# A change to a kernel

A Trainium2 kernel in Tile for eight cores. Each change is traced through the code before it is run; then its result is given, and at the end why.

## The inputs

From the reference program:

~~~python
kernel_name = 'mk_flamingo_gated_d2_seqx_r8_06e8e5'
~~~

The reference program's inputs, by name, type and shape, before any split over the cores:

~~~text
x: bfloat16 [32, 128, 128]
ctx_1024: bfloat16 [32, 128, 128]
g_xattn: bfloat16 [2]
g_ffn: bfloat16 [2]
L0_xattn_Wq: bfloat16 [128, 128]
L0_xattn_bq: bfloat16 [128]
L0_xattn_Wk: bfloat16 [128, 128]
L0_xattn_bk: bfloat16 [128]
L0_xattn_Wv: bfloat16 [128, 128]
L0_xattn_bv: bfloat16 [128]
L0_xattn_Wo: bfloat16 [128, 128]
L0_xattn_bo: bfloat16 [128]
L0_ffn_Wg: bfloat16 [128, 8]
L0_ffn_W1: bfloat16 [8, 128, 256]
L0_ffn_W2: bfloat16 [8, 256, 128]
L1_xattn_Wq: bfloat16 [128, 128]
L1_xattn_Wkv: bfloat16 [128, 256]
L1_ffn_gate_w: bfloat16 [8, 128]
L1_ffn_w1: bfloat16 [8, 128, 512]
L1_ffn_b1: bfloat16 [8, 512]
L1_ffn_w2: bfloat16 [8, 512, 128]
L1_ffn_b2: bfloat16 [8, 128]
~~~

## The kernel

This version passes the check below.

~~~python
import numpy as np
import ml_dtypes
import concourse.bass as bass
import concourse.tile as tile
from concourse import mybir
from concourse.kernels.custom_comms.mesh import (
    tile_mesh_allgather_device,
    tile_mesh_alltoall_device,
)
BF = mybir.dt.bfloat16
F16 = mybir.dt.float16
F32 = mybir.dt.float32
I32 = mybir.dt.int32
U32 = mybir.dt.uint32
ACT = mybir.ActivationFunctionType
ALU = mybir.AluOpType
AX = mybir.AxisListType
NB = 4
P = 128
H = 16
E = 8
CAP = 512
KEY_SHIFT = 10
STEPS = (61200, 3600, 212, 13, 1, 0)
NS = len(STEPS) - 1
SAFE = 60.0
EXP_SET = "natural_log_exp_and_others"
USE_IF = True
IF_ENGINES = (mybir.EngineType.PE, mybir.EngineType.DVE, mybir.EngineType.Activation)
Y0_DVE = (3, 4, 5)
DG_POOL = (3, 6)
SPLIT = 2
TOK_GROUPS = ((0, 2), (2, 4))
GROUPS = [list(range(8))]
def input_shard_spec():
    return {"x": (("core_a", "core_b", "hbm"), None, None),
            "ctx_1024": (("core_a", "core_b", "hbm"), None, None)}
def _consts():
    p = np.arange(P)
    a = {"ident": np.eye(P)}
    b = {"cent": np.eye(P) - 1.0 / P,
         "mask16": (p[:, None] // 8 == np.arange(16)[None, :])}
    q = p % 64
    hs = np.zeros((P, 8))
    for h in range(8):
        hs[:, h] = (q < 32) & (p // 64 * 4 + q // 8 == h)
    b["hsel"] = hs
    f = {"ident32": np.eye(P)}
    m = np.zeros((P, 4))
    for j in range(4):
        m[:, j] = np.where(q < 32, q // 8 == j, (q < 36) & (q - 32 == j))
    f["mask"] = m
    f["ksel"] = ((q >= 32) * 1.0)[:, None]
    w = (p // 8 + 1.0)[:, None]
    f["thr0"] = w * STEPS[0]
    f["dw"] = np.concatenate([w * (STEPS[i + 1] - STEPS[i]) for i in range(NS)], 1)
    f["pre0"] = w * STEPS[1]
    f["steps"] = np.concatenate([np.full((P, 17), STEPS[i]) for i in range(NS)], 1)
    def pack(d, dt):
        off, cols, o = {}, [], 0
        for k, v in d.items():
            v = np.asarray(v, np.float64)
            off[k] = (o, o + v.shape[1])
            o += v.shape[1]
            cols.append(v)
        return np.ascontiguousarray(np.concatenate(cols, 1).astype(dt)), off
    return pack(a, ml_dtypes.bfloat16), pack(b, ml_dtypes.bfloat16), pack(f, np.float32)
def kernel(tc, ins, outs):
    nc = tc.nc
    out = outs[0]
    consts = []
    for n, (arr, off) in enumerate(_consts()):
        consts.append((nc.inline_tensor(arr, name=f"const{n}"), list(arr.shape), off))
    from contextlib import ExitStack
    st = ExitStack()
    with st:
        cp = st.enter_context(tc.sbuf_pool(name="cp", bufs=1))
        st.enter_context(tc.manual_schedule(engines={mybir.EngineType.Activation, mybir.EngineType.PE, mybir.EngineType.DVE, mybir.EngineType.Pool}))
        wk = st.enter_context(tc.sbuf_pool(name="wk", bufs=2))
        ps_s = st.enter_context(tc.psum_pool(name="ps_s", bufs=2))
        ps_a = st.enter_context(tc.psum_pool(name="ps_a", bufs=4))
        def T(shape, dt, name):
            return cp.tile(shape, dt, name=name)
        def W(shape, dt, name, bufs=2):
            return wk.tile(shape, dt, name=name, bufs=bufs)
        def PS(shape, dt, name):
            return ps_a.tile(shape, dt, name=name, tag="a")
        def BS(b):
            return slice(b * P, (b + 1) * P)
        ct = [T(s, F32 if i == 2 else BF, f"ct{i}") for i, (_, s, _) in enumerate(consts)]
        def C(i, k):
            o = consts[i][2][k]
            return ct[i][:, o[0]:o[1]]
        x_sb = T([P, NB, P], BF, "x_sb")
        ctx_sb = T([P, NB, P], BF, "ctx_sb")
        w4 = T([P, 4, P], BF, "w4")
        names4 = ("L0_xattn_Wq", "L0_xattn_Wk", "L0_xattn_Wv", "L0_xattn_Wo")
        brow = T([1, 2, 2, 2, 64], BF, "brow")
        nc.vector.memset(brow[:, 0], 0.0)
        nc.vector.memset(brow[:, 1], 1.0)
        wq0p = T([P, 2, 2, 64], BF, "wq0p")
        wk0p = T([P, 2, 2, 64], BF, "wk0p")
        wq1p = T([P, 2, 2, 64], BF, "wq1p")
        wk1p = T([P, 2, 2, 64], BF, "wk1p")
        for t in (wq0p, wk0p, wq1p, wk1p):
            nc.gpsimd.memset(t[:], 0.0)
        nc.sync.dma_start(out=x_sb[:], in_=ins["x"][:, :, :].rearrange("b p d -> p b d"))
        nc.scalar.dma_start(out=ctx_sb[:], in_=ins["ctx_1024"][:, :, :].rearrange("b p d -> p b d"))
        nc.scalar.dma_start(out=ct[0][:], in_=consts[0][0][:, :])
        nc.scalar.preload_act_table_set(EXP_SET)
        nc.sync.dma_start(out=w4[:, 1, :], in_=ins[names4[1]][:, :])
        nc.sync.dma_start(out=w4[:, 0, :], in_=ins[names4[0]][:, :])
        nc.sync.dma_start(out=ct[2][:], in_=consts[2][0][:, :])
        for i, k in ((1, "L0_xattn_bk"), (0, "L0_xattn_bq")):
            nc.sync.dma_start(out=brow[:, i].rearrange("o a s r -> o (a s) r")[:, :, 0:32],
                              in_=ins[k][:].rearrange("(o a r) -> o a r", o=1, a=4))
        nc.sync.dma_start(out=w4[:, 2, :], in_=ins[names4[2]][:, :])
        nc.sync.dma_start(out=w4[:, 3, :], in_=ins[names4[3]][:, :])
        nc.sync.dma_start(out=ct[1][:], in_=consts[1][0][:, :])
        g4 = T([P, 4], BF, "g4")
        nc.sync.dma_start(out=g4[:, 0:2], in_=ins["g_xattn"][:].rearrange("(o d) -> o d", o=1).broadcast_to([P, 2]))
        nc.sync.dma_start(out=g4[:, 2:4], in_=ins["g_ffn"][:].rearrange("(o d) -> o d", o=1).broadcast_to([P, 2]))
        bvo = T([P, 2], BF, "bvo")
        nc.sync.dma_start(out=bvo[:, 0:1], in_=ins["L0_xattn_bv"][:].rearrange("(p o) -> p o", o=1))
        nc.sync.dma_start(out=bvo[:, 1:2], in_=ins["L0_xattn_bo"][:].rearrange("(p o) -> p o", o=1))
        bo_r = T([1, P], BF, "bo_r")
        nc.sync.dma_start(out=bo_r[:], in_=ins["L0_xattn_bo"][:].rearrange("(o d) -> o d", o=1))
        wg0 = T([P, E], BF, "wg0")
        nc.sync.dma_start(out=wg0[:], in_=ins["L0_ffn_Wg"][:, :])
        w1_0 = T([P, E, 256], BF, "w1_0")
        nc.sync.dma_start(out=w1_0[:], in_=ins["L0_ffn_W1"][:, :, :].rearrange("e d f -> d e f"))
        w2_0 = T([P, E, 2, P], BF, "w2_0")
        nc.sync.dma_start(out=w2_0[:], in_=ins["L0_ffn_W2"][:, :, :].rearrange("e (p c) d -> p e c d", c=2))
        wq1 = T([P, P], BF, "wq1")
        nc.sync.dma_start(out=wq1[:], in_=ins["L1_xattn_Wq"][:, :])
        wkv1 = T([P, 2 * P], BF, "wkv1")
        nc.sync.dma_start(out=wkv1[:], in_=ins["L1_xattn_Wkv"][:, :])
        gw_sb = T([E, P], BF, "gw_sb")
        nc.sync.dma_start(out=gw_sb[:], in_=ins["L1_ffn_gate_w"][:, :])
        b2_sb = T([E, P], BF, "b2_sb")
        nc.sync.dma_start(out=b2_sb[:], in_=ins["L1_ffn_b2"][:, :])
        w1_1 = T([P, E, 512], BF, "w1_1")
        nc.sync.dma_start(out=w1_1[:], in_=ins["L1_ffn_w1"][:, :, :].rearrange("e d f -> d e f"))
        w1_r = T([P, E, 512], BF, "w1_r")
        nc.sync.dma_start(out=w1_r[:], in_=ins["L1_ffn_w1"][:, P - 1:P, :].rearrange("e d f -> d e f").broadcast_to([P, E, 512]))
        w2_1 = T([P, E, 4, P], BF, "w2_1")
        nc.sync.dma_start(out=w2_1[:], in_=ins["L1_ffn_w2"][:, :, :].rearrange("e (p c) d -> p e c d", c=4))
        ident = C(0, "ident")
        ident32 = C(2, "ident32")
        ones_r = T([1, P], BF, "ones_r")
        nc.vector.memset(ones_r[:], 1.0)
        mhalf = T([P, NB, 1], F32, "mhalf")
        nc.gpsimd.memset(mhalf[:], -0.5)
        eps = T([P, 1], F32, "eps")
        nc.vector.memset(eps[:], 1e-5)
        eidx = T([P, NB, E], U32, "eidx")
        for e in range(E):
            nc.gpsimd.memset(eidx[:, :, e:e + 1], E - 1 - e)
        ident8 = T([P, P, E], BF, "ident8")
        nc.gpsimd.tensor_copy(ident8[:], ident.unsqueeze(2).to_broadcast([P, P, E]))
        mex = T([P, 2, P], BF, "mex")
        nc.gpsimd.memset(mex[:], 0.0)
        xn_d = T([P, NB, P], BF, "xn_d")
        nc.gpsimd.memset(xn_d[:, :, P - 1:P], 1.0)
        class LN:
            def __init__(self, xs, name, raw=None):
                self.xs, self.raw, self.name = xs, raw, name
                self.mv = T([P, NB, 2], F32, "mv" + name)
                self.rstd = T([P, NB, 1], F32, "rstd" + name)
                self.xt = T([P, NB, P], BF, "xt" + name)
                self.xns, self.pl, self.st, self.nm, self.nb = {}, {}, {}, {}, {}
                if raw is not None:
                    self.pr = T([P, NB, E], F32, "pr" + name)
                    self.ex = T([P, NB, E], F32, "ex" + name)
            def stats_only(self, b):
                stt = W([P, 6], F32, "stt", bufs=4)
                nc.vector.bn_stats(stt[:], self.xs[:, b, :])
                nc.vector.bn_aggr(self.mv[:, b, :], stt[:])
            def bn(self, b):
                self.st[b] = W([P, 6], F32, "stt", bufs=4)
                nc.vector.bn_stats(self.st[b][:], self.xs[:, b, :])
            def aggr(self, b):
                nc.vector.bn_aggr(self.mv[:, b, :], self.st[b][:])
            def stats(self, bs):
                for b in bs:
                    self.bn(b)
                for b in bs:
                    self.aggr(b)
            def rstds(self, r, act=False):
                if not act:
                    nc.gpsimd.tensor_scalar(self.rstd[:, r], self.mv[:, r, 1:2], 1e-5, None, ALU.add)
                    nc.gpsimd.tensor_tensor(self.rstd[:, r], self.rstd[:, r], mhalf[:, r], ALU.pow)
                    return
                nc.scalar.activation(self.rstd[:, r], self.mv[:, r, 1:2], ACT.Ln, bias=eps[:, 0:1])
                nc.scalar.activation(self.rstd[:, r], self.rstd[:, r], ACT.Exp, scale=-0.5)
            def negmax(self, r, pl):
                self.pl[r.start] = pl
                nm = W([P, r.stop - r.start, 1], F32, "nm")
                self.nm[r.start] = nm
                nc.vector.tensor_reduce(nm[:], pl, axis=AX.X, op=ALU.max, negate=True)
            def nbias(self, r):
                nb = W([P, r.stop - r.start, 1], F32, "nb")
                self.nb[r.start] = nb
                nc.vector.tensor_tensor(nb[:], self.nm[r.start][:], self.rstd[:, r], ALU.mult)
            def softmax_a(self, r):
                for b in range(r.start, r.stop):
                    i = b - r.start
                    nc.scalar.activation(self.ex[:, b], self.pl[r.start][:, i], ACT.Exp, bias=self.nb[r.start][:, i], scale=self.rstd[:, b])
            def softmax_b(self, r):
                n = r.stop - r.start
                ex = self.ex[:, r]
                rs = W([P, n, 1], F32, "rs")
                nc.vector.tensor_reduce(rs[:], ex, axis=AX.X, op=ALU.add)
                yield
                nc.vector.reciprocal(rs[:], rs[:])
                yield
                nc.vector.tensor_tensor(self.pr[:, r], ex, rs[:].to_broadcast([P, n, E]), ALU.mult)
            def xn(self, b):
                self.xns[b] = W([P, P], BF, "xn", bufs=4)
                nc.vector.tensor_scalar(self.xns[b][:], self.xs[:, b, :], self.mv[:, b, 0:1], self.rstd[:, b, :], ALU.subtract, ALU.mult)
            def xn_t(self, b, pt):
                nc.tensor.transpose(pt, self.xns[b][:], ident)
        def kproj(wkp, bias, hf, kb, dve=False):
            pk = PS([P, 512], F32, "pk")
            nc.tensor.matmul(pk[:], lhsT=wkp[:, hf].rearrange("p s r -> p (s r)"), rhs=ctxT[:], start=True, stop=True)
            if dve:
                nc.vector.tensor_scalar(kb[:, hf, :], pk[:], bias, None, ALU.add)
            else:
                nc.scalar.activation(kb[:, hf, :], pk[:], ACT.Identity, bias=bias)
        def kmask(kt, hf, kb, js=range(4)):
            for j in js:
                nc.vector.tensor_scalar(kt[:, hf, j, :], kb[:, hf, :], C(2, "mask")[:, j:j + 1], None, ALU.mult)
        def vproj(wv, v):
            pv = PS([P, NB, P], F32, "pv")
            for b in range(NB):
                nc.tensor.matmul(pv[:, b, :], lhsT=ctxT[:, BS(b)], rhs=wv, start=True, stop=True)
            return lambda: nc.vector.tensor_copy(v[:].rearrange("p b h e -> p (b h) e")[:, :, 0:8], pv[:].rearrange("p b (h e) -> p (b h) e", e=8))
        vs = [T([P, NB, H, 9], BF, f"v{i}") for i in range(2)]
        for v in vs:
            nc.gpsimd.memset(v[:, :, :, 8:9], 1.0)
        sqs = {}
        def square(src, name):
            sqs[name] = W([P, 2, 512], BF, "sq")
            for hf in range(2):
                nc.gpsimd.tensor_tensor(sqs[name][:, hf], src[:, hf], src[:, hf], ALU.mult)
        def square_b(src, name, b0, b1):
            if name not in sqs:
                sqs[name] = W([P, 2, 512], BF, "sq")
            c = slice(b0 * P, b1 * P)
            nc.gpsimd.tensor_tensor(sqs[name][:, :, c], src[:, :, c], src[:, :, c], ALU.mult)
        def sqmax_a(name, pn, now=True):
            sq = sqs[name]
            for hf in range(2):
                for b in range(NB):
                    nc.tensor.matmul(pn[:, hf * NB + b, :], lhsT=sq[:, hf, BS(b)], rhs=C(1, "hsel"), start=True, stop=True)
            mm = T([P, 1], F32, "sqm" + name)
            def rest():
                nc.vector.tensor_reduce(mm[:], pn.rearrange("p a h -> p (a h)"), axis=AX.X, op=ALU.max)
                return mm
            return rest() if now else rest
        def sqmax_b(mm, name, pm, now=True):
            nc.tensor.transpose(pm, mm[:], ident32)
            mx = T([1, 1], F32, "sqx" + name)
            def rest():
                nc.vector.tensor_reduce(mx[:], pm, axis=AX.X, op=ALU.max)
                return mx
            return rest() if now else rest
        class Attn:
            def __init__(self, ln, wqp, bq, kt, v, scale, name, split=False):
                self.split = split
                self.ln, self.wqp, self.bq, self.kt, self.v, self.scale = ln, wqp, bq, kt, v, scale
                self.qt = T([P, 2, 512], BF, "qt" + name)
                self.flag = T([1, 1], I32, "flag" + name)
                self.name = name
                self.sT, self.pT, self.bankA, self.o, self.banks = {}, {}, {}, {}, {}
            def q(self, b, pq):
                for hf in range(2):
                    nc.tensor.matmul(pq[:, hf, :], lhsT=self.wqp[:, hf].rearrange("p s r -> p (s r)"), rhs=self.ln.xt[:, b, :], start=True, stop=True)
                nc.scalar.activation(self.qt[:, :, BS(b)], pq, ACT.Copy)
            def q_all(self, hf, dve=False):
                pq = PS([P, 512], F32, "pqa")
                nc.tensor.matmul(pq[:], lhsT=self.wqp[:, hf].rearrange("p s r -> p (s r)"), rhs=self.ln.xt[:].rearrange("p b t -> p (b t)"), start=True, stop=True)
                if dve:
                    nc.vector.tensor_scalar(self.qt[:, hf, :], pq[:], self.bq[:, hf:hf + 1], None, ALU.add)
                else:
                    nc.scalar.activation(self.qt[:, hf, :], pq[:], ACT.Identity, bias=self.bq[:, hf:hf + 1])
            def check(self, qmx, kmx):
                ok = W([1, 1], F32, "ok")
                nc.vector.tensor_tensor(ok[:], qmx[:], kmx[:], ALU.mult)
                nc.vector.tensor_scalar(self.flag[:], ok[:], (SAFE / self.scale) ** 2, None, ALU.is_gt)
            def unit(self, u):
                return (u // 2, u % 2) if self.split else (u // 4 * 2 + u % 2, u // 2 % 2)
            def redo(self, b, reuse=True):
                qt, kt = self.qt, self.kt
                if True:
                    for hf in range(2):
                        sm = ps_s.tile([P, 2, 4, P], F32, name="sm", tag="s")
                        for s in range(2):
                            rs = slice(64 * s, 64 * s + 32)
                            nc.tensor.matmul(sm[:, s], lhsT=qt[rs, hf, BS(b)], rhs=kt[rs, hf, :, BS(b)], start=True, stop=True)
                        nc.vector.tensor_reduce(mex[:, hf].rearrange("p (s r) -> p s r", s=2)[:, :, 32:36], sm[:], axis=AX.X, op=ALU.max, negate=True)
                    pm = ps_s.tile([P, 2, P], BF, name="pm", tag="s")
                    for hf in range(2):
                        nc.tensor.transpose(pm[:, hf, :], mex[:, hf, :], ident)
                    for s in range(2):
                        nc.vector.tensor_copy(qt[64 * s + 32:64 * s + 36, :, BS(b)], pm[64 * s + 32:64 * s + 36, :, :])
                for u in (v for v in range(8) if self.unit(v)[0] == b):
                    self.S(u)
                    self.exp(u)
                    self.av(u, reuse)
            def S(self, u):
                b, hf = self.unit(u)
                sT = ps_s.tile([P, 2, 4, P], F32, name="sT", tag="s")
                self.sT[u] = sT
                for j in range(4):
                    for s in range(2):
                        rs = slice(64 * s, 64 * s + 64)
                        nc.tensor.matmul(sT[:, s, j, :], lhsT=self.kt[rs, hf, j, BS(b)], rhs=self.qt[rs, hf, BS(b)], start=True, stop=True)
            def exp(self, u):
                pT = W([P, 8, P], BF, "pT", bufs=4)
                self.pT[u] = pT
                nc.scalar.activation(pT[:], self.sT[u][:].rearrange("p s j q -> p (s j) q"), ACT.Exp, scale=self.scale)
            def av(self, u, reuse=False):
                b, hf = self.unit(u)
                if not reuse and (u % 4 == 0 or (self.split and u == 6)):
                    self.alloc(b)
                po = self.po(b)
                for h in range(8):
                    nc.tensor.matmul(po[:, hf * 8 + h, :], lhsT=self.pT[u][:, h, :], rhs=self.v[:, b, hf * 8 + h, :], start=True, stop=True)
            def alloc(self, b):
                self.bankA[b // 2] = self.banks[b] = PS([P, 512], F32, "bankA")
                if not self.split or b == 0:
                    self.banks[b + 1] = self.banks[b]
            def po(self, b):
                i = 0 if self.split and b >= 2 else b % 2
                return self.banks[b][:, 144 * i:144 * i + 144].rearrange("p (h e) -> p h e", e=9)
            def norm(self, g):
                po = self.bankA[g][:, 0:288].rearrange("p (h e) -> p h e", e=9)
                rc = W([P, 2 * H, 1], F32, "rc")
                nc.vector.reciprocal(rc[:], po[:, :, 8:9])
                o = W([P, 2 * H, 8], BF if self.name == "0" else F32, "o" + self.name)
                nc.vector.tensor_tensor(o[:], po[:, :, 0:8], rc[:].to_broadcast([P, 2 * H, 8]), ALU.mult)
                self.o[g] = o[:].rearrange("p (b h) e -> p b (h e)", b=2)
            def norm1(self, b):
                po = self.po(b)
                rc = W([P, H, 1], F32, "rc1")
                nc.vector.reciprocal(rc[:], po[:, :, 8:9])
                o = W([P, H, 8], F32, "o1b")
                nc.vector.tensor_tensor(o[:], po[:, :, 0:8], rc[:].to_broadcast([P, H, 8]), ALU.mult)
                return o[:].rearrange("p h e -> p (h e)")
        def tiebroken(pr, name):
            k = T([P, NB, E], F32, "tb" + name)
            nc.vector.tensor_scalar(k[:].bitcast(U32), pr[:].bitcast(U32), 0xFFFFFFF8, None, ALU.bitwise_and)
            nc.vector.tensor_tensor(k[:].bitcast(U32), k[:].bitcast(U32), eidx[:], ALU.bitwise_or)
            return k
        lnA = LN(x_sb, "a")
        lnA.stats(range(NB))
        lnA.rstds(slice(0, NB), True)
        pc = PS([P, NB, P], BF, "ptc")
        for b in range(NB):
            nc.tensor.transpose(pc[:, b, :], ctx_sb[:, b, :], ident)
        ctxT = T([P, 512], BF, "ctxT")
        nc.scalar.activation(ctxT[:], pc[:].rearrange("p b k -> p (b k)"), ACT.Copy)
        pw = PS([P, 4, P], BF, "ptw")
        for i in (1, 0):
            nc.tensor.transpose(pw[:, i, :], w4[:, i, :], ident)
            nc.vector.tensor_copy((wq0p, wk0p)[i][:, :, :, 0:32], pw[:, i, :].rearrange("p (a s r) -> p a s r", a=2, s=2))
        pbc = PS([P, 4], F32, "pbc")
        for i in range(4):
            nc.tensor.matmul(pbc[:, i:i + 1], lhsT=brow[:, i // 2, i % 2].rearrange("o s r -> o (s r)"), rhs=ones_r[:, 0:1], start=True, stop=True)
        bcol = T([P, 4], F32, "bcol")
        nc.vector.tensor_copy(bcol[:], pbc[:])
        kb0 = T([P, 2, 512], BF, "kb0")
        kt0 = T([P, 2, 4, 512], BF, "kt0")
        kproj(wk0p, bcol[:, 2:3], 0, kb0)
        pnx = PS([P, NB, P], BF, "pnx")
        for b in range(NB):
            lnA.xn(b)
            nc.tensor.transpose(pnx[:, b, :], lnA.xns[b][:], ident)
        kmask(kt0, 0, kb0)
        nc.scalar.activation(lnA.xt[:], pnx[:], ACT.Copy)
        at0 = Attn(lnA, wq0p, bcol[:, 0:2], kt0, vs[0], 8 ** -0.5, "0")
        at0.q_all(0)
        kproj(wk0p, bcol[:, 3:4], 1, kb0, dve=True)
        at0.S(0)
        at0.q_all(1, dve=True)
        at0.S(1)
        for i in (2, 3):
            nc.tensor.transpose(pw[:, i, :], w4[:, i, :], ident)
        kmask(kt0, 1, kb0)
        wom = T([P, 144], BF, "wom")
        wv0 = T([P, P], BF, "wv0")
        nc.vector.tensor_copy(wv0[:], pw[:, 2, :])
        wv0t, wo0t = wv0[:], wom[:, 0:128]
        bo2 = T([1, 144], BF, "bo2")
        tg = T([P, 4], F32, "tg")
        x1 = T([P, NB, P], F32, "x1")
        lnB = LN(x1, "b", raw=True)
        pr0 = lnB.pr
        key_i = T([P, NB, E], U32, "key_i")
        key = T([P, NB, E], F32, "key")
        k16 = T([P, NB, E, 16], F32, "k16")
        krep = T([P, NB, P], F32, "krep")
        xrT = T([P, NB, P], BF, "xrT")
        wc = T([P, 2, E], BF, "wc")
        fs = {}
        def hilo(src, hi, lo, name, p=P, scale=1.0):
            f = T([p, E], F32, name)
            nc.vector.tensor_scalar(f[:], src, scale, None, ALU.mult)
            yield
            nc.vector.tensor_copy(hi, f[:])
            yield
            nc.vector.tensor_tensor(lo, f[:], hi, ALU.subtract)
        def both(*gens):
            gens = list(gens)
            while gens:
                gens = [g for g in gens if next(g, gens) is None]
        prep = {}
        def prep0(u):
            if u == 0:
                nc.scalar.activation(tg[:], g4[:], ACT.Exp, scale=2.0)
                nc.vector.tensor_scalar(tg[:], tg[:], 1.0, None, ALU.add)
                pm = PS([P, 512], F32, "pm0")
                nc.tensor.matmul(pm[0:1, 0:128], lhsT=bvo[:, 0:1], rhs=wo0t, start=True, stop=True)
                nc.tensor.matmul(pm[:, 128:129], lhsT=wo0t, rhs=bvo[:, 0:1], start=True, stop=True)
                nc.tensor.matmul(pm[:, 136:144], lhsT=C(1, "cent"), rhs=wg0[:], start=True, stop=True)
                wch = hilo(pm[:, 136:144], wc[:, 0], wc[:, 1], "wcf")
                next(wch)
                nc.vector.reciprocal(tg[:], tg[:])
                next(wch)
                nc.vector.tensor_tensor(bo2[:, 0:128], pm[0:1, 0:128], bo_r[:], ALU.add)
                next(wch, None)
                prep["bcol"] = T([P, 1], BF, "bcol2")
                nc.vector.tensor_tensor(prep["bcol"][:], pm[:, 128:129], bvo[:, 1:2], ALU.add)
                nc.vector.tensor_scalar(tg[:], tg[:], -2.0, 1.0, ALU.mult, ALU.add)
            if u == 1:
                prep["pxr"] = pxr = PS([P, NB, P], BF, "pxr")
                for b in range(NB):
                    nc.tensor.transpose(pxr[:, b, :], x_sb[:, b, :], ident)
                nc.vector.tensor_copy(xrT[:], pxr[:])
            if u == 2:
                pm = PS([P, 512], F32, "pm2")
                for i in range(2):
                    nc.tensor.matmul(pm[:, 144:152], lhsT=w4[:, 3, :], rhs=wc[:, i], start=i == 0, stop=i == 1)
                for i in range(2):
                    nc.tensor.matmul(pm[0:1, 152:160], lhsT=prep["bcol"][:], rhs=wc[:, i], start=i == 0, stop=i == 1)
                both(hilo(pm[:, 144:152], wom[:, 128:136], wom[:, 136:144], "mf", scale=tg[:, 0:1]),
                     hilo(pm[0:1, 152:160], bo2[:, 128:136], bo2[:, 136:144], "bf", p=1, scale=tg[0:1, 0:1]))
        oTs, bankB = {}, {}
        c8 = lambda ap: ap.rearrange("p (a h) -> p a h", h=8)
        R = lambda g: slice(2 * g, 2 * g + 2)
        pb3 = lambda ap: ap.rearrange("p (b d) -> p b d", b=2)
        def c_ot(g):
            pot = pb3(at0.bankA[g][:, 288:416].bitcast(BF))
            for i in range(2):
                nc.tensor.transpose(pot[:, i], at0.o[g][:, i], ident)
            oTs[g] = W([P, 2, P], BF, "oT")
            nc.vector.tensor_copy(oTs[g][:], pot)
        def c_px(g):
            if g not in bankB:
                bankB[g] = PS([P, 512], F32, "bankB")
            px = bankB[g][:, 0:272].rearrange("p (b d) -> p b d", b=2)
            for i in range(2):
                nc.tensor.matmul(px[:, i], lhsT=ones_r[:], rhs=bo2[:, 0:136], start=True, stop=False)
                nc.tensor.matmul(px[:, i, 128:136], lhsT=ones_r[:], rhs=bo2[:, 136:144], start=False, stop=False)
                for k in range(2):
                    nc.tensor.matmul(px[:, i, 128:136], lhsT=xrT[:, 2 * g + i], rhs=wc[:, k], start=False, stop=False)
                nc.tensor.matmul(px[:, i, 128:136], lhsT=oTs[g][:, i], rhs=wom[:, 136:144], start=False, stop=False)
                nc.tensor.matmul(px[:, i], lhsT=oTs[g][:, i], rhs=wom[:, 0:136], start=False, stop=True)
        pxv = lambda g: bankB[g][:, 0:272].rearrange("p (b d) -> p b d", b=2)
        def c_x1(g):
            nc.vector.scalar_tensor_tensor(x1[:, R(g)], pxv(g)[:, :, 0:128], tg[:, 0:1], x_sb[:, R(g)], ALU.mult, ALU.add)
        def c_nm(g):
            lnB.negmax(R(g), pxv(g)[:, :, 128:136])
        def c_key(g):
            nc.vector.tensor_scalar(key_i[:, R(g)], pr0[:, R(g)].bitcast(U32), KEY_SHIFT, None, ALU.logical_shift_right)
            nc.vector.tensor_copy(k16[:, R(g)].rearrange("p b e w -> p (b e) w"), key_i[:, R(g)].rearrange("p b e -> p (b e)").unsqueeze(2).to_broadcast([P, 2 * E, 16]))
        def c_kt(g):
            for i in range(2):
                nc.tensor.transpose(at0.bankA[g][:, i * P:(i + 1) * P], k16[:, 2 * g + i].rearrange("p e w -> p (e w)"), ident32)
        def c_krep(g):
            nc.scalar.activation(krep[:, R(g)], pb3(at0.bankA[g][:, 0:256]), ACT.Copy)
        def c_xn(g):
            pt = pb3(bankB[g][:, 272:400].bitcast(BF))
            for i in range(2):
                lnB.xn(2 * g + i)
            for i in range(2):
                lnB.xn_t(2 * g + i, pt[:, i])
            nc.vector.tensor_copy(lnB.xt[:, R(g)], pt)
            nc.vector.tensor_copy(key[:, R(g)], key_i[:, R(g)])
        def check(at, kb, pa, pb_, kmx=None):
            q_m = sqmax_a("q" + at.name, pa[0])
            k_m = None if kb is None else sqmax_a("k" + at.name, pa[1])
            yield
            q_x = sqmax_b(q_m, "q" + at.name, pb_[0])
            if kb is not None:
                kmx = sqmax_b(k_m, "k" + at.name, pb_[1])
            yield
            at.check(q_x, kmx)
        v_copy = vproj(wv0t, vs[0])
        v_copy()
        nc.vector.tensor_copy(wo0t, pw[:, 3, :])
        square(at0.qt[:], "q0")
        square(kb0[:], "k0")
        nc.gpsimd.tensor_copy(wq1p[:, :, :, 0:32], wq1[:].rearrange("p (a s r) -> p a s r", a=2, s=2))
        nc.gpsimd.tensor_copy(wk1p[:, :, :, 0:32], wkv1[:, 0:P].rearrange("p (a s r) -> p a s r", a=2, s=2))
        for u in range(8):
            at0.exp(u)
            if 0 < u < 7:
                at0.S(u + 1)
            if u:
                at0.av(u - 1)
            if 0 < u < 4:
                prep0(u - 1)
            if u == 4:
                at0.norm(0)
            if u == 5:
                c_ot(0)
                pck0 = PS([P, 512], F32, "pck0")
                ck0 = check(at0, kb0, (c8(pck0[:, 0:64]), c8(pck0[:, 64:128])), (pck0[0:1, 128:256], pck0[0:1, 256:384]))
                next(ck0)
            if u == 6:
                c_px(0)
                next(ck0)
            if u == 7:
                next(ck0, None)
        at0.av(7)
        def fallback0(g):
            for b in (2 * g, 2 * g + 1):
                at0.redo(b)
            if g == 0:
                at0.norm(0)
                c_ot(0)
                c_px(0)
        if USE_IF:
            f0 = nc.values_load(at0.flag[:], engines=IF_ENGINES, min_val=0, max_val=1)
            for g in range(2):
                with tc.If(f0 == 1, preferred_fallthrough_block=False):
                    fallback0(g)
        at0.norm(1)
        c_x1(0)
        c_ot(1)
        for b in (0, 1):
            lnB.bn(b)
        c_nm(0)
        for b in (0, 1):
            lnB.aggr(b)
        lnB.rstds(R(0), True)
        c_px(1)
        kt1 = T([P, 2, 4, 512], BF, "kt1")
        kb1 = T([P, 2, 512], BF, "kb1")
        pk1 = ps_s.tile([P, 2, 512], F32, name="pk1", tag="s")
        pv1 = ps_s.tile([P, 2, 512], F32, name="pv1", tag="s")
        pv1v = pv1[:, 0].rearrange("p (b t) -> p b t", b=NB)
        for hf in range(2):
            nc.tensor.matmul(pk1[:, hf], lhsT=wk1p[:, hf].rearrange("p s r -> p (s r)"), rhs=ctxT[:], start=True, stop=True)
        c_x1(1)
        lnB.nbias(R(0))
        lnB.softmax_a(R(0))
        for b in (2, 3):
            lnB.bn(b)
        c_nm(1)
        for b in (2, 3):
            lnB.aggr(b)
        lnB.rstds(R(1), True)
        for b in range(NB):
            nc.tensor.matmul(pv1v[:, b], lhsT=ctxT[:, BS(b)], rhs=wkv1[:, P:2 * P], start=True, stop=True)
        sb0 = lnB.softmax_b(R(0))
        next(sb0)
        lnB.nbias(R(1))
        next(sb0)
        lnB.softmax_a(R(1))
        next(sb0, None)
        c_key(0)
        c_kt(0)
        nc.scalar.activation(kb1[:, 0, :], pk1[:, 0], ACT.Identity, bias=C(2, "ksel"))
        c_krep(0)
        for _ in lnB.softmax_b(R(1)):
            pass
        c_key(1)
        c_kt(1)
        c_krep(1)
        nc.scalar.activation(kb1[:, 1, :], pk1[:, 1], ACT.Identity, bias=C(2, "ksel"))
        nc.scalar.activation(vs[1][:].rearrange("p b h e -> p (b h) e")[:, :, 0:8], pv1v.rearrange("p b (h e) -> p (b h) e", e=8), ACT.Copy)
        c_xn(0)
        c_xn(1)
        kall = T([P, NB * P], F32, "kall")
        tile_mesh_alltoall_device(tc, kall[:], krep[:].rearrange("p b t -> p (b t)"), "R (S w) f -> S (w R) f", sizes={"w": 16}, replica_groups=GROUPS)
        square(kb1[:], "k1")
        for j in range(4):
            nc.gpsimd.tensor_tensor(kt1[:, 1, j, :], kb1[:, 1, :], C(2, "mask")[:, j:j + 1].to_broadcast([P, 512]), ALU.mult)
        y0 = T([P, E, NB, P], BF, "y0")
        xtB = lnB.xt[:].rearrange("p b t -> p (b t)")
        hT0, py0 = {}, {}
        def ffn0_up(e):
            pu = ps_s.tile([P, 2, 512], F32, name="pu", tag="s")
            for c in range(2):
                nc.tensor.matmul(pu[:, c, :], lhsT=w1_0[:, e, :].rearrange("p (f c) -> p c f", c=2)[:, c, :], rhs=xtB, start=True, stop=True)
            hT0[e] = W([P, 2, 512], BF, "hT0", bufs=3)
            nc.scalar.activation(hT0[e][:], pu[:], ACT.Gelu)
        def ffn0_down(e, evac=True):
            py0[e] = PS([P, NB, P], F32, "py")
            for b in range(NB):
                for c in range(2):
                    nc.tensor.matmul(py0[e][:, b, :], lhsT=hT0[e][:, c, BS(b)], rhs=w2_0[:, e, c, :], start=c == 0, stop=c == 1)
            if evac:
                ffn0_evac(e)
        def ffn0_evac(e):
            if e in Y0_DVE:
                nc.vector.tensor_copy(y0[:, e], py0[e][:])
            else:
                nc.scalar.activation(y0[:, e], py0[e][:], ACT.Copy)
        thr = C(2, "thr0")
        junk = T([P, 512], BF, "junk")
        jk = T([P, 17], F32, "jk")
        mask16 = C(1, "mask16")
        pre = C(2, "pre0")
        ffn0_up(0)
        psr = PS([P, 512], F32, "psr")
        pn1 = psr[:, 0:64]
        gsum = T([E, 1], F32, "gsum")
        gwc = T([E, P], F32, "gwc")
        lnD_raw = T([P, E], F32, "gwT")
        tb0 = T([P, NB, E], F32, "tb0")
        prg = T([P, NB, E], F32, "prg")
        gaps = {}
        def gap(i):
            if i < 4:
                kmask(kt1, 0, kb1, (i,))
            if i == 0:
                nc.vector.tensor_scalar(tb0[:].bitcast(U32), pr0[:].bitcast(U32), 0xFFFFFFF8, None, ALU.bitwise_and)
            if i == 1:
                nc.vector.tensor_tensor(tb0[:].bitcast(U32), tb0[:].bitcast(U32), eidx[:], ALU.bitwise_or)
            if i == 2:
                nc.vector.tensor_scalar(prg[:], pr0[:], tg[:, 2:3], None, ALU.mult)
            if i == 3:
                nc.vector.tensor_scalar(gwc[:], gw_sb[:], gsum[:], None, ALU.subtract)
                gaps["m"] = gaps["m"]()
            if i == 4:
                gaps["kmx"] = gaps["x"]()
                nc.vector.tensor_copy(lnD_raw[:], gaps["pm"][:, 128:128 + E])
        def gap_pe(i):
            if i == 0:
                ffn0_up(1)
            if i == 2:
                gaps["m"] = sqmax_a("k1", pn1.rearrange("p (a h) -> p a h", h=8), False)
            if i == 3:
                gaps["pm"] = psr[:, 64:200]
                gaps["x"] = sqmax_b(gaps["m"], "k1", psr[0:1, 64:192], False)
                nc.tensor.transpose(gaps["pm"][:, 128:128 + E], gwc[:], ident32[0:E, 0:E])
        nc.vector.tensor_reduce(gsum[:], gw_sb[:], axis=AX.X, op=ALU.add)
        nc.vector.tensor_scalar(gsum[:], gsum[:], 1.0 / P, None, ALU.mult)
        for i in range(NS):
            cnt = T([P, 1], F16, f"cnt{i}")
            nc.vector.tensor_scalar(junk[:], kall[:], thr, 0.0, ALU.is_ge, ALU.add, accum_out=cnt[:])
            gap(i)
            pct = psr[:, 200 + 16 * i:216 + 16 * i]
            nc.tensor.matmul(pct, lhsT=cnt[:].to_broadcast([P, P]), rhs=mask16, start=True, stop=True)
            gap_pe(i)
            d = T([P, 1], F32, f"d{i}")
            nc.vector.tensor_scalar(jk[:, 0:16], pct, CAP - 0.5, 0.0, ALU.is_ge, ALU.add, accum_out=d[:])
            nthr = T([P, 1], F32, f"thr{i + 1}")
            nc.vector.scalar_tensor_tensor(nthr[:], d[:], float(STEPS[i]), pre, ALU.mult, ALU.add)
            if i + 1 < NS:
                npre = T([P, 1], F32, f"pre{i + 1}")
                nc.vector.tensor_tensor(npre[:], nthr[:], C(2, "dw")[:, i + 1:i + 2], ALU.add)
                pre = npre[:]
            thr = nthr[:]
            ffn0_down(i, evac=i not in Y0_DVE)
            if i + 2 < E:
                ffn0_up(i + 2)
        tall = T([P, 8, 1], F32, "tall")
        tile_mesh_allgather_device(tc, tall[:], thr, "R p f -> S p R f", replica_groups=GROUPS)
        ffn0_down(5, evac=False)
        ffn0_up(7)
        ffn0_evac(3)
        sel = T([P, NB, E], F32, "sel")
        nc.vector.tensor_tensor(sel[:], key[:], tall[:].rearrange("p e o -> p o e").to_broadcast([P, NB, E]), ALU.is_ge)
        val = T([P, NB, E], F32, "val")
        nc.vector.scalar_tensor_tensor(val[:], sel[:], 2.0 ** -60, tb0[:], ALU.add, ALU.mult)
        best = T([P, NB, 1], F32, "best")
        nc.vector.tensor_reduce(best[:], val[:], axis=AX.X, op=ALU.max)
        ffn0_evac(4)
        nc.vector.tensor_tensor(val[:], val[:], best[:].to_broadcast([P, NB, E]), ALU.is_equal)
        ffn0_down(6)
        gate = T([P, NB, E], BF, "gate0")
        nc.vector.tensor_tensor(gate[:], val[:], prg[:], ALU.mult)
        ffn0_down(7)
        nc.scalar.preload_act_table_set(EXP_SET)
        x2 = T([P, NB, P], F32, "x2")
        lnC = LN(x2, "c")
        x3 = T([P, NB, P], F32, "x3")
        at1 = Attn(lnC, wq1p, None, kt1, vs[1], 128 ** -0.5, "1", split=True)
        pbank, pqs, dgs = {}, {}, {}
        pzs = {}
        def p0_dve(b):
            dgs[b] = W([P, P, E], BF, "dg8", bufs=4)
            (nc.gpsimd if b == 3 else nc.vector).tensor_tensor(dgs[b][:], ident8[:], gate[:, b:b + 1, :].to_broadcast([P, P, E]), ALU.mult)
        def p0_pe(b, i=0):
            if i == 0:
                pbank[b] = PS([P, 512], F32, "pbank")
            else:
                pbank[b] = pbank[b - 1]
            pzs[b] = pbank[b][:, i * P:(i + 1) * P]
            for e in range(E):
                nc.tensor.matmul(pzs[b], lhsT=dgs[b][:, :, e], rhs=y0[:, e, b, :], start=e == 0, stop=e == E - 1)
        def p1(b0, b1):
            nc.vector.tensor_tensor(x2[:, b0:b1], pbank[b0][:, 0:(b1 - b0) * P].rearrange("p (b d) -> p b d", b=b1 - b0), x1[:, b0:b1], ALU.add)
            lnC.stats(range(b0, b1))
        def p_t(b0, b1):
            n = b1 - b0
            pt = pbank[b0][:, 256:256 + 64 * n].bitcast(BF).rearrange("p (b d) -> p b d", b=n)
            for b in range(b0, b1):
                lnC.xn(b)
                lnC.xn_t(b, pt[:, b - b0])
            nc.vector.tensor_copy(lnC.xt[:, b0:b1], pt)
        def p_q(b0, b1, dve=True):
            n = b1 - b0
            pq = PS([P, 2, n * P], F32, "pq")
            for hf in range(2):
                nc.tensor.matmul(pq[:, hf], lhsT=wq1p[:, hf].rearrange("p s r -> p (s r)"), rhs=lnC.xt[:, b0:b1].rearrange("p b t -> p (b t)"), start=True, stop=True)
            if dve:
                nc.vector.tensor_copy(at1.qt[:, :, b0 * P:b1 * P], pq[:])
            else:
                nc.scalar.activation(at1.qt[:, :, b0 * P:b1 * P], pq[:], ACT.Copy)
        lnD = LN(x3, "d", raw=True)
        pr1 = lnD.pr
        xrs = {}
        def d_x3(g):
            at1.norm(g)
            nc.vector.scalar_tensor_tensor(x3[:, R(g)], at1.o[g], tg[:, 1:2], x2[:, R(g)], ALU.mult, ALU.add)
            lnD.stats(range(2 * g, 2 * g + 2))
        def d_x3b(b):
            o = at1.norm1(b)
            nc.vector.scalar_tensor_tensor(x3[:, b], o, tg[:, 1:2], x2[:, b], ALU.mult, ALU.add)
            lnD.stats(range(b, b + 1))
        def d_bank(g):
            bankB[g] = PS([P, 512], F32, "bankB")
        def d_tr(bs):
            for b in bs:
                nc.tensor.transpose(bankB[b // 2][:, (b % 2) * P:(b % 2 + 1) * P], x3[:, b, :], ident32)
        xr = T([P, NB, P], F32, "xr")
        def d_raw(r):
            i, n = r.start % 2, r.stop - r.start
            nc.scalar.activation(xr[:, r], bankB[r.start // 2][:, i * P:(i + n) * P].rearrange("p (b d) -> p b d", b=n), ACT.Copy)
        def d_lg(r):
            i, n = r.start % 2, r.stop - r.start
            lg = bankB[r.start // 2][:, 256 + 8 * i:256 + 8 * (i + n)].rearrange("p (b e) -> p b e", b=n)
            for j in range(n):
                nc.tensor.matmul(lg[:, j], lhsT=xr[:, r.start + j], rhs=lnD_raw[:], start=True, stop=True)
            lnD.negmax(r, lg)
        def d_xn(g):
            pt = pb3(bankB[g][:, 272:400].bitcast(BF))
            for i in range(2):
                b = 2 * g + i
                nc.vector.tensor_scalar(xn_d[:, b, 0:P - 1], x3[:, b, 0:P - 1], lnD.mv[:, b, 0:1], lnD.rstd[:, b, :], ALU.subtract, ALU.mult)
            for i in range(2):
                nc.tensor.transpose(pt[:, i], xn_d[:, 2 * g + i, :], ident)
            nc.vector.tensor_copy(lnD.xt[:, R(g)], pt)
        def d_sm(r):
            lnD.nbias(r)
            lnD.softmax_a(r)
        def d_sm2(r):
            for _ in lnD.softmax_b(r):
                pass
        def warm(n):
            pw = ps_s.tile([P, 512], F32, name="pwarm", tag="s")
            for _ in range(n):
                nc.tensor.matmul(pw[:], lhsT=w2_1[:, 0, 0, :], rhs=w1_1[:, 0, :], start=True, stop=True)
        def p1b(b):
            nc.vector.tensor_tensor(x2[:, b], pzs[b], x1[:, b], ALU.add)
            lnC.bn(b)
        def p_xn(b, pt):
            lnC.xn(b)
            lnC.xn_t(b, pt)
        p0_dve(0)
        ffn0_evac(5)
        p0_dve(3)
        nc.gpsimd.tensor_tensor(w1_1[:], w1_1[:], w1_r[:], ALU.subtract)
        nc.sync.dma_start(out=w1_1[P - 1:P].rearrange("o e f -> o (e f)"), in_=ins["L1_ffn_b1"][:, :].rearrange("(o e) f -> o (e f)", o=1))
        p0_pe(0)
        p0_dve(1)
        p0_pe(1)
        p0_dve(2)
        p1b(0)
        lnC.aggr(0)
        lnC.rstds(slice(0, 1), True)
        p0_pe(2)
        p1b(1)
        lnC.aggr(1)
        lnC.rstds(slice(1, 2), True)
        pts = [pbank[b][:, 256:320].bitcast(BF) for b in (0, 1)]
        p_xn(0, pts[0])
        p1b(2)
        nc.vector.tensor_copy(lnC.xt[:, 0], pts[0])
        p_q(0, 1, dve=False)
        p0_pe(3, 1)
        p_xn(1, pts[1])
        at1.S(0)
        at1.alloc(0)
        p1b(3)
        nc.vector.tensor_copy(lnC.xt[:, 1], pts[1])
        lnC.aggr(2)
        lnC.aggr(3)
        lnC.rstds(slice(2, 4), True)
        at1.exp(0)
        at1.S(1)
        p_q(1, 2)
        square_b(at1.qt[:], "q1", 0, 2)
        p_t(2, 4)
        at1.exp(1)
        at1.S(2)
        p_q(2, 4)
        square_b(at1.qt[:], "q1", 2, 4)
        at1.av(0)
        at1.exp(2)
        at1.S(3)
        at1.av(1)
        at1.exp(3)
        at1.S(4)
        at1.av(2)
        at1.exp(4)
        at1.S(5)
        at1.av(3)
        at1.exp(5)
        d_x3(0)
        lnD.rstds(R(0))
        pck = PS([P, 512], F32, "pck")
        ck = check(at1, None, (c8(pck[:, 0:64]),), (pck[0:1, 128:256],), gaps["kmx"])
        at1.S(6)
        at1.av(4)
        at1.exp(6)
        at1.S(7)
        next(ck)
        at1.exp(7)
        at1.av(5)
        d_bank(0)
        d_tr((0, 1))
        d_raw(R(0))
        next(ck)
        at1.av(6)
        next(ck, None)
        at1.av(7)
        def fallback1(g):
            for b in (2 * g, 2 * g + 1):
                at1.redo(b, reuse=g == 1)
            if g == 0:
                d_x3(0)
                lnD.rstds(R(0), True)
                d_tr((0, 1))
                d_raw(R(0))
        if USE_IF:
            f1 = nc.values_load(at1.flag[:], engines=IF_ENGINES, min_val=0, max_val=1)
            for g in range(2):
                with tc.If(f1 == 1, preferred_fallthrough_block=False):
                    fallback1(g)
        d_x3b(2)
        d_lg(R(0))
        d_bank(1)
        d_tr((2,))
        d_x3b(3)
        d_raw(slice(2, 3))
        d_sm(R(0))
        d_lg(slice(2, 3))
        lnD.rstds(slice(2, 4), True)
        d_tr((3,))
        d_raw(slice(3, 4))
        d_xn(0)
        d_sm(slice(2, 3))
        d_lg(slice(3, 4))
        d_sm(slice(3, 4))
        d_xn(1)
        xtD = lnD.xt[:].rearrange("p b t -> p (b t)")
        def gate_weights():
            d_sm2(slice(0, NB))
            tb1 = tiebroken(pr1, "1")
            m1 = T([P, NB, 1], F32, "t1")
            nc.vector.tensor_reduce(m1[:], tb1[:], axis=AX.X, op=ALU.max)
            k2 = T([P, NB, E], F32, "k2")
            nc.vector.tensor_tensor(k2[:], tb1[:], m1[:].to_broadcast([P, NB, E]), ALU.is_lt)
            nc.vector.tensor_tensor(k2[:], k2[:], tb1[:], ALU.mult)
            m2 = T([P, NB, 1], F32, "t2")
            nc.vector.tensor_reduce(m2[:], k2[:], axis=AX.X, op=ALU.max)
            g1 = T([P, NB, E], F32, "g1")
            nc.vector.tensor_tensor(g1[:], tb1[:], m2[:].to_broadcast([P, NB, E]), ALU.is_ge)
            nc.vector.tensor_tensor(g1[:], g1[:], pr1[:], ALU.mult)
            sm = T([P, NB, 1], F32, "t3")
            nc.vector.tensor_reduce(sm[:], g1[:], axis=AX.X, op=ALU.add)
            nc.vector.tensor_scalar(sm[:], sm[:], 1e-9, None, ALU.add)
            nc.vector.reciprocal(sm[:], sm[:])
            nc.vector.tensor_scalar(sm[:], sm[:], tg[:, 3:4], None, ALU.mult)
            nc.vector.tensor_tensor(g1[:], g1[:], sm[:].to_broadcast([P, NB, E]), ALU.mult)
            nc.vector.tensor_copy(g1b[:], g1[:])
            return g1
        g1b = T([P, NB, E], BF, "g1b")
        def bias2(b0, b1):
            n = b1 - b0
            pgt = PS([P, 512], F32, "pgt")
            gv = pgt[0:E, 256:256 + 64 * n].bitcast(BF).rearrange("p (b d) -> p b d", b=n)
            for i in range(n):
                nc.tensor.transpose(gv[:, i], g1b[:, b0 + i, :], ident)
            g1T = W([E, n, P], BF, "g1T")
            nc.vector.tensor_copy(g1T[:], gv)
            yield
            pb2 = pgt[:, 0:128 * n].rearrange("p (b d) -> p b d", b=n)
            for i in range(n):
                nc.tensor.matmul(pb2[:, i, :], lhsT=g1T[:, i, :], rhs=b2_sb[:], start=True, stop=True)
            nc.vector.tensor_tensor(x4[:, b0:b1], pb2, x4[:, b0:b1], ALU.add)
        x4 = T([P, NB, P], F32, "x4")
        hT1, up_done = {}, {}
        mine = T([P, NB, P], BF, "mine")
        def up1(seg):
            e, b0, b1 = seg
            n = (b1 - b0) * P
            hT1[seg] = W([P, 4, 256], BF, "hT1", bufs=4)
            pu = ps_s.tile([P, 4, 256], F32, name="pu1", tag="s")
            for c in range(4):
                nc.tensor.matmul(pu[:, c, 0:n], lhsT=w1_1[:, e, :].rearrange("p (f c) -> p c f", c=4)[:, c, :], rhs=xtD[:, b0 * P:b1 * P], start=True, stop=True)
            nc.scalar.activation(hT1[seg][:, :, 0:n], pu[:, :, 0:n], ACT.Gelu)
        def down1(seg):
            e, b0, b1 = seg
            py = PS([P, b1 - b0, P], F32, "py1")
            for b in range(b0, b1):
                for c in range(4):
                    nc.tensor.matmul(py[:, b - b0, :], lhsT=hT1[seg][:, c, BS(b - b0)], rhs=w2_1[:, e, c, :], start=c == 0, stop=c == 3)
            for b in range(b0, b1):
                seen[b] += 1
                nc.vector.scalar_tensor_tensor(mine[:, b, :] if seen[b] == E else x4[:, b, :], py[:, b - b0, :], g1[:, b, e:e + 1],
                                               x4[:, b, :] if seen[b] > 1 else x3[:, b, :], ALU.mult, ALU.add)
            if seen[b0] == E:
                send(b0, b1)
        def send(b0, b1):
            n = (b1 - b0) * P
            every = T([P, 8, n], BF, f"every{b0}")
            tile_mesh_allgather_device(tc, every[:], mine[:, b0:b1].rearrange("p b d -> p (b d)"), "R p f -> S p R f", replica_groups=GROUPS)
            oview = out[:, :, :].rearrange("(r b) p d -> p b r d", r=8)
            eview = every[:].rearrange("p r (b d) -> p b r d", b=b1 - b0)
            for b in range(b0, b1):
                nc.sync.dma_start(out=oview[:, b], in_=eview[:, b - b0])
        seen = [0] * NB
        items = [(e, 0, 2) for e in range(E)] + [(e, 2, 4) for e in range(E - SPLIT)]
        items += [(e, b, b + 1) for b in (2, 3) for e in range(E - SPLIT, E)]
        up1(items[0])
        up1(items[1])
        g1 = gate_weights()
        for i in range(1, len(items) + 1):
            if i + 1 < len(items):
                up1(items[i + 1])
            down1(items[i - 1])
            if i in (3, 11):
                bias = bias2(*items[i][1:])
                next(bias)
            if i in (4, 12):
                next(bias, None)
~~~

## The check

Each version is built for the chip and then run in the instruction-level simulator with its race detector on. The run must end, and the outputs must be finite and agree with the reference within bounds. A version can fail by a data race, a semaphore race, a deadlock, NaN or inf, wrong values, a read of memory that it has not written, or a refusal by the build. The simulator fills memory that was never written with NaN and refuses most reads of bytes that still belong to an earlier tile. Tile gives a tile its slot at its first write; tiles of one tag take their slots in the order in which the code first writes them, while other ready work may be reordered; a deadlock over slots is found when the kernel is built. The race detector takes semaphore waits and drains, with what follows from them, as order. Queue order serves between TensorE's matmuls and transposes, except in the row-tile case below; on another engine it does not order a compute instruction's write after an earlier compute instruction's read, whatever the distance. It also counts as data races, when nothing orders them, two engines on one PSUM bank and 32-partition quadrant, reads included; two matmuls from different row tiles of one tiling mode into one bank and quadrant; and two Pool instructions in which different Q7 cores both read or both write the same 16 partitions, the cores being counted from each operand's start partition. A wait on an engine's compute instruction covers its earlier compute instructions. Most reads of SBUF or PSUM bytes last written under another tensor's name are refused, padding included.

## Change 1, to the kernel above

~~~diff
--- before.py
+++ after.py
@@ -277,6 +277,11 @@
                 for hf in range(2):
                     nc.tensor.matmul(pq[:, hf, :], lhsT=self.wqp[:, hf].rearrange("p s r -> p (s r)"), rhs=self.ln.xt[:, b, :], start=True, stop=True)
                 nc.scalar.activation(self.qt[:, :, BS(b)], pq, ACT.Copy)
+            def q_pe(self, hf):
+                self.pq = PS([P, 512], F32, "pqa")
+                nc.tensor.matmul(self.pq[:], lhsT=self.wqp[:, hf].rearrange("p s r -> p (s r)"), rhs=self.ln.xt[:].rearrange("p b t -> p (b t)"), start=True, stop=True)
+            def q_ev(self, hf):
+                nc.scalar.activation(self.qt[:, hf, :], self.pq[:], ACT.Identity, bias=self.bq[:, hf:hf + 1])
             def q_all(self, hf, dve=False):
                 pq = PS([P, 512], F32, "pqa")
                 nc.tensor.matmul(pq[:], lhsT=self.wqp[:, hf].rearrange("p s r -> p (s r)"), rhs=self.ln.xt[:].rearrange("p b t -> p (b t)"), start=True, stop=True)
@@ -383,7 +388,7 @@
         at0.q_all(0)
         kproj(wk0p, bcol[:, 3:4], 1, kb0, dve=True)
         at0.S(0)
-        at0.q_all(1, dve=True)
+        at0.q_pe(1)
         at0.S(1)
         for i in (2, 3):
             nc.tensor.transpose(pw[:, i, :], w4[:, i, :], ident)
@@ -489,25 +494,30 @@
             nc.vector.tensor_copy(lnB.xt[:, R(g)], pt)
             nc.vector.tensor_copy(key[:, R(g)], key_i[:, R(g)])
         def check(at, kb, pa, pb_, kmx=None):
-            q_m = sqmax_a("q" + at.name, pa[0])
-            k_m = None if kb is None else sqmax_a("k" + at.name, pa[1])
+            q_m = sqmax_a("q" + at.name, pa[0], False)
+            k_m = None if kb is None else sqmax_a("k" + at.name, pa[1], False)
+            q_m = q_m()
+            k_m = k_m and k_m()
             yield
-            q_x = sqmax_b(q_m, "q" + at.name, pb_[0])
-            if kb is not None:
-                kmx = sqmax_b(k_m, "k" + at.name, pb_[1])
+            q_x = sqmax_b(q_m, "q" + at.name, pb_[0], False)
+            k_x = None if kb is None else sqmax_b(k_m, "k" + at.name, pb_[1], False)
             yield
+            q_x = q_x()
+            kmx = k_x() if k_x else kmx
             at.check(q_x, kmx)
-        v_copy = vproj(wv0t, vs[0])
-        v_copy()
-        nc.vector.tensor_copy(wo0t, pw[:, 3, :])
-        square(at0.qt[:], "q0")
-        square(kb0[:], "k0")
-        nc.gpsimd.tensor_copy(wq1p[:, :, :, 0:32], wq1[:].rearrange("p (a s r) -> p a s r", a=2, s=2))
-        nc.gpsimd.tensor_copy(wk1p[:, :, :, 0:32], wkv1[:, 0:P].rearrange("p (a s r) -> p a s r", a=2, s=2))
         for u in range(8):
             at0.exp(u)
+            if u == 0:
+                at0.q_ev(1)
             if 0 < u < 7:
                 at0.S(u + 1)
+            if u == 1:
+                vproj(wv0t, vs[0])()
+                nc.vector.tensor_copy(wo0t, pw[:, 3, :])
+                square(at0.qt[:], "q0")
+                square(kb0[:], "k0")
+                nc.gpsimd.tensor_copy(wq1p[:, :, :, 0:32], wq1[:].rearrange("p (a s r) -> p a s r", a=2, s=2))
+                nc.gpsimd.tensor_copy(wk1p[:, :, :, 0:32], wkv1[:, 0:P].rearrange("p (a s r) -> p a s r", a=2, s=2))
             if u:
                 at0.av(u - 1)
             if 0 < u < 4:
@@ -520,7 +530,6 @@
                 ck0 = check(at0, kb0, (c8(pck0[:, 0:64]), c8(pck0[:, 64:128])), (pck0[0:1, 128:256], pck0[0:1, 256:384]))
                 next(ck0)
             if u == 6:
-                c_px(0)
                 next(ck0)
             if u == 7:
                 next(ck0, None)
@@ -531,12 +540,12 @@
             if g == 0:
                 at0.norm(0)
                 c_ot(0)
-                c_px(0)
         if USE_IF:
             f0 = nc.values_load(at0.flag[:], engines=IF_ENGINES, min_val=0, max_val=1)
             for g in range(2):
                 with tc.If(f0 == 1, preferred_fallthrough_block=False):
                     fallback0(g)
+        c_px(0)
         at0.norm(1)
         c_x1(0)
         c_ot(1)
~~~

### Trace

1. The diff, hunk by hunk.
   - Hunk 1 adds `q_pe` (matmul into a `PS` tile "pqa", tag "a", kept in `self.pq`) and `q_ev` (an ACT Identity with bias, from that tile into `qt[:, hf, :]`).
   - Hunk 2 replaces `at0.q_all(1, dve=True)` by `at0.q_pe(1)`.
   - Hunk 3 makes `check` issue its PE work first and its DVE reduces later, on `pck0` and `pck` (tag "a"). It also moves `vproj`, the `wo0t` copy, the squares and the `wq1p`/`wk1p` copies into the loop at `u == 1`, and places `q_ev(1)` at `u == 0`.
   - Hunk 4 drops `c_px(0)` at `u == 6` (`bankB[0]`, reader of `oTs[0]`).
   - Hunk 5 drops `c_px(0)` from `fallback0` and puts one `c_px(0)` after both `tc.If` blocks.

2. `q_pe`/`q_ev`. The operands are those of `q_all`. The moving operand has 512 columns, the output is [128, 512] fp32, one bank, and the bias is a [P, 1] SBUF slice of `bcol`. ACT may read PSUM and write SBUF. Does `qt[:, 1]` exist before a reader needs it? For `at0`, `unit(u)` is `(u // 4 * 2 + u % 2, u // 2 % 2)`: u=0 gives (0,0), u=1 gives (1,0), u=2 gives (0,1). `S(0)` and `S(1)` therefore read hf=0 only. `S(2)` is issued at u=1, after `q_ev(1)` at u=0. The half is written in time.

3. Slots of tag "a" (four) near that place. The first writes run ptc, ptw, pbc, pk, pnx, pqa, pk, pqa, pv, bankA, pm0.
   - `pw` (ptw) stays live until `nc.vector.tensor_copy(wo0t, pw[:, 3, :])`, now at u=1.
   - The second pqa stays live until ACT runs `q_ev(1)`, after `exp(0)`.
   - At pv the live tiles are pw and pv, since PE reaches it behind `S(2)`, which already needs `q_ev(1)`. bankA and pm0 then make at most four.
   
   Could there be a cycle? ACT's `exp(0)` waits for `S(0)` only, and `q_ev(1)` waits for the `q_pe` matmul, which sits before `S(1)` on PE. `S(2)` waits for `exp(0)` (ps_s slot) and `q_ev(1)`, both earlier on ACT. None of these leads back.

4. The moved block at u=1. `vproj(wv0t, vs[0])()` reads `wv0`, copied before the loop, and fills `vs[0]` columns 0:8; column 8 comes from a Pool memset. `av(0)` comes later in the same trip. `prep0(0)` reads `wo0t` and runs after `av(0)`, behind the copy. `square(at0.qt[:], "q0")` reads both halves, and `q_ev(1)` was traced one trip earlier. `wq1p` and `wk1p` are read after the loop. All Pool operands in the block start at partition 0, so each core keeps its own partitions. No reader is ahead of its writer.

5. `check` for `at0`. At u=5 the matmuls for q and k write `pck0[:, 0:64]` and `pck0[:, 64:128]`, then two DVE reduces follow. Does a later start=True spoil the first group? By the Trainium skill's PSUM page, a first matmul clears the has_written bits of the bank and not its data, and every group here is a single matmul. PE and DVE on that bank are ordered by Tile's bank-level dependences. `k_m and k_m()` calls the closure, since a function is truthy. At u=6 the transposes write `pck0[0:1, 128:256]` and `[0:1, 256:384]`; at u=7 the reduces and `at.check` run. The flag exists before `values_load`.

6. `check` for `at1`. `kb` is None, so `k_m` and `k_x` are None and `kmx` keeps `gaps["kmx"]`. `pck` now lives across `at1.av(6)`, which allocates (`self.split and u == 6`). Live then are bankA from `av(4)`, pck, `bankB[0]` and the new bankA for b=3: four. The bankA of `av(0)` was freed by `d_x3(0)`, earlier on DVE than the pending reduce. Four tiles fit four slots. Inside `fallback1(0)` one more bank is taken, but by then the third `next(ck, None)` has finished with pck.

7. The removal of `c_px(0)` at u=6. `bankB[0]` then gets its first write at the new call after the Ifs. Live tiles there are `bankA[0]`, `bankA[1]` and `bankB[0]`, so space is no issue. `c_x1(0)` and `c_nm(0)` read `bankB[0]` after the new call. Order is kept.

8. The moved `c_px(0)` and its operand. It reads `lhsT=oTs[g][:, i]`. Which tile does `oTs[0]` name when that line is traced? `c_ot` ends with
   `oTs[g] = W([P, 2, P], BF, "oT")`
   `nc.vector.tensor_copy(oTs[g][:], pot)`.
   The first call, at u=5, makes oT tile number 1 and writes it unconditionally. `fallback0(0)` is traced inside `with tc.If(f0 == 1, ...)` and calls `c_ot(0)` again, which rebinds `oTs[0]` to oT tile number 2. The Python body of the If is traced whatever the runtime flag is.

9. Before the change, `fallback0` called `c_px(0)` within the same If, writing again into the already existing `bankB[0]`, so the rebinding was harmless: the tile outlived the branch only as a Python name. Now the sole `c_px(0)` stands after both blocks, and its matmuls read tile number 2. The only writer of tile number 2 is the DVE copy inside the If.

10. What happens when the branch is not taken? Tag "oT" has `bufs=2`, so tile 1 holds one slot and tile 2 can take the other. Nothing else named oT precedes it; `c_ot(1)` comes later and makes tile 3. With f0 equal to 0 the copy is skipped and the bytes that `c_px(0)` loads were never written. If tile 2 instead took the released slot of tile 1, the bytes would belong to an earlier tile, which is refused as well. Tile 1, the properly filled one, has no PE reader left.

11. Is the branch taken? The flag is `ok > (SAFE / self.scale) ** 2`, with 60 / 8**-0.5 ≈ 169.7 and a square of 28800. It is set only when the largest squared head norms of q and k multiply to more than that. q comes from layer-normed tokens over eight-wide heads, and the guard is a safety path. The drawn values are not printed, but a product above 28800 would need unusually large projections. A flag of 0 is the expected case; with a flag of 1 the block would fill tile 2 and the result would be right.

12. Consequence with flag 0. Both `nc.tensor.matmul(px[:, i, 128:136], lhsT=oTs[g][:, i], ...)` and the one on `wom[:, 0:136]` read unwritten SBUF. The fill is NaN, so px, `x1[:, 0:2]` and the router logits would be NaN as well, but the read comes first.

13. Weighing. The q split, the loop move and the reordered check all close. The one fault is the read of `oTs[0]` outside the conditional block that alone writes it. It is met on every schedule when the fallback is not taken. The forecast is a failure as a read of never-written memory; NaN on the way is the same fault seen one instruction later, and is the nearest alternative label.

Verdict before the run: it reads memory that it has not written, or goes out of bounds (chance of passing: 4 in 100).

### Result

The version read memory that it had not written, or went out of bounds.

~~~text
concourse.bass_interp.WorkerFailure: Worker process crashed during simulation: 1 (exit code 1), 2 (exit code 1), 3 (exit code 1), 4 (exit code 1), 5 (exit code 1), 6 (exit code 1), 7 (exit code 1), 8 (exit code 1)
Worker 1 raised RuntimeError: Attempt to read data for sbuf tensor oT_645 (id: 100) accessed memory that's uninitialized
(The other workers' errors are in this exception's `raised`, and on stderr.)
~~~

## Trying a fix

Steps 8 to 10 found this fault: oT_645 in the message is likely the second oT tile, read uninitialized by c_px(0). A repair must keep oTs[0] on one tile across the branch, as c_px already does for bankB.

~~~diff
--- before.py
+++ after.py
@@ -460,5 +460,6 @@
             for i in range(2):
                 nc.tensor.transpose(pot[:, i], at0.o[g][:, i], ident)
-            oTs[g] = W([P, 2, P], BF, "oT")
+            if g not in oTs:
+                oTs[g] = W([P, 2, P], BF, "oT")
             nc.vector.tensor_copy(oTs[g][:], pot)
         def c_px(g):
~~~

The copy at u == 5 always fills the tile, the branch refills it when taken, and c_px(0) after the join reads that same tile. Tag oT now holds two tiles in two slots, so no slot wait is added. The remaining risk is a race further on that the crash hid, in the late q_ev(1), the moved block or the longer-lived pck; the counts of four banks appear to hold. Chance of passing: 88 in 100.

The patched version passed the check.

The pass confirms that `c_px(0)` after the Ifs now reads written bytes and that the rest of change 1 raised no further fault in the simulator; the patched version was not run on a chip. The patch cures the fault and gives up no part of the change. In worker 1 the branch is not taken, so its refill of the same tile rests on the code there. The try's "must" is too strict: a `c_px(0)` beside each `c_ot(0)`, as before the change, would also cure the read, but it would take back the move.

## Why change 1 failed

The rule comes from the code: a Python name is bound when a block is traced, while a write inside `with tc.If(...)` happens only when the branch is taken. Before the change each `c_px(0)` stood beside the `c_ot(0)` that filled its tile, one on the main path and one in the branch. By the code, a chip would also be harmed: the matmuls would use bytes unrelated to group 0's output (not run).

The trace in hindsight. Steps 8 to 10 decided it, and they hold. The run settles step 11's open doubt for worker 1, whose error is printed: its flag was 0, since a taken branch would have written the tile. Step 11 rested on drawn input values that are not printed; its 28800 recounts correctly (3600 × 8). Step 10 left open unwritten bytes or an earlier tile's bytes, and the message says uninitialized. The patched version passed, which agrees with step 13 that the other parts of the change close.

To carry over. When a read is moved out of a conditional block to after it, check whether a helper traced inside the block rebinds the Python name to a new tile that only the block writes.
